# Overlapping weight-sum reductions with the prepare loop, rebuilding the attention projection matrix on chip, moving node-phase loads to the ScalarE queue, and clearing old semaphores by range

A Trainium2 kernel in raw Bass, reviewed for correctness before it was run.

## The reference

~~~python
import numpy as np
import jax
import jax.numpy as jnp
def _softmax(x, axis=-1):
    return jax.nn.softmax(x, axis=axis)
def _gelu(x):
    return jax.nn.gelu(x, approximate=True)
def _silu(x):
    return jax.nn.silu(x)
def _sigmoid(x):
    return jax.nn.sigmoid(x)
def _layernorm(x, axis=-1, eps=1e-05):
    m = jnp.mean(x, axis=axis, keepdims=True)
    v = jnp.var(x, axis=axis, keepdims=True)
    return (x - m) / jnp.sqrt(v + eps)
def _scatter_add(tgt, idx, src, axis=0):
    return tgt.at[idx].add(src)
def _segment_sum(src, seg, n):
    return jax.ops.segment_sum(src, seg, n)
kernel_name = 'mk_gnn_preln_d2_gnn_r8_046941'
def setup_inputs(seed: int=0):
    np.random.seed(seed)
    _w = jnp.asarray
    def _rec_inputs():
        import jax
        import jax.numpy as jnp
        _gk = jax.random.key(seed)
        x = -0.0002117 + 1 * jax.random.normal(jax.random.fold_in(_gk, 1), (6250, 256), jnp.float32)
        src = jax.random.randint(jax.random.fold_in(_gk, 2), (100000,), 0, 6250, jnp.int32)
        dst = jax.random.randint(jax.random.fold_in(_gk, 3), (100000,), 0, 6250, jnp.int32)
        _o = jnp.argsort(dst, stable=True)
        src = src[_o]
        dst = dst[_o]
        edge_attr_64 = 0.000279952 + 1.00013 * jax.random.normal(jax.random.fold_in(_gk, 11), (100000, 64), jnp.float32)
        return (x, src, dst, edge_attr_64)
    x, src, dst, edge_attr_64 = _rec_inputs()
    def _L0_gnn_setup():
        import jax, jax.numpy as jnp
        import numpy as np
        N = 12500
        E = 40000
        CIN = 256
        EDIM = 64
        EEMB = 256
        H = 1024
        LN_EPS = 1e-05
        def _ln(x, g, b):
            m = jnp.mean(x, axis=-1, keepdims=True)
            v = jnp.var(x, axis=-1, keepdims=True)
            return (x - m) * jax.lax.rsqrt(v + LN_EPS) * g + b
        key = jax.random.key(seed)
        ks = jax.random.split(key, 16)
        def w(k, i, o):
            return (jax.random.normal(k, (i, o), jnp.float32) / np.sqrt(i)).astype(jnp.float32)
        return {'x': jax.random.normal(ks[0], (N, CIN), jnp.float32), 'edge_index': jax.random.randint(ks[1], (2, E), 0, N, dtype=jnp.int64), 'edge_attr': jax.random.normal(ks[2], (E, EDIM), jnp.float32), 'eps': jnp.float32(0.0), 'ee_w1': w(ks[3], EDIM, EEMB), 'ee_b1': jnp.zeros((EEMB,), jnp.float32), 'ee_w2': w(ks[4], EEMB, CIN), 'ee_b2': jnp.zeros((CIN,), jnp.float32), 'w1': w(ks[5], CIN, H), 'b1': jnp.zeros((H,), jnp.float32), 'g1': jnp.ones((H,), jnp.float32), 'be1': jnp.zeros((H,), jnp.float32), 'w2': w(ks[6], H, H), 'b2': jnp.zeros((H,), jnp.float32), 'g2': jnp.ones((H,), jnp.float32), 'be2': jnp.zeros((H,), jnp.float32), 'w3': w(ks[7], H, CIN), 'b3': jnp.zeros((CIN,), jnp.float32), 'bn_g': jnp.ones((CIN,), jnp.float32), 'bn_b': jnp.zeros((CIN,), jnp.float32)}
    _L0_gnn_all = _L0_gnn_setup()
    _L0_gnn_in = {k: v for k, v in _L0_gnn_all.items() if k in ('eps', 'ee_w1', 'ee_b1', 'ee_w2', 'ee_b2', 'w1', 'b1', 'g1', 'be1', 'w2', 'b2', 'g2', 'be2', 'w3', 'b3', 'bn_g', 'bn_b')}
    del _L0_gnn_all
    def _L1_gnn_setup():
        import jax, jax.numpy as jnp
        import numpy as np
        N = 6250
        E = 100000
        F_IN = 256
        K = 8
        F_OUT = 32
        NEG_SLOPE = 0.2
        key = jax.random.key(seed)
        k1, k2, k3, k4, k5, k6 = jax.random.split(key, 6)
        x = jax.random.normal(k1, (N, F_IN), dtype=jnp.float32)
        edge_index = jax.random.randint(k2, (2, E), 0, N, dtype=jnp.int64)
        W = jax.random.normal(k3, (F_IN, K * F_OUT), dtype=jnp.float32) * (2.0 / (F_IN + K * F_OUT)) ** 0.5
        b = jax.random.uniform(k4, (K * F_OUT,), dtype=jnp.float32)
        a_src = jax.random.normal(k5, (1, K, F_OUT), dtype=jnp.float32) * (2.0 / (K * F_OUT + 1)) ** 0.5
        a_trg = jax.random.normal(k6, (1, K, F_OUT), dtype=jnp.float32) * (2.0 / (K * F_OUT + 1)) ** 0.5
        return {'x': x, 'edge_index': edge_index, 'W': W, 'b': b, 'a_src': a_src, 'a_trg': a_trg}
    _L1_gnn_all = _L1_gnn_setup()
    _L1_gnn_in = {k: v for k, v in _L1_gnn_all.items() if k in ('W', 'b', 'a_src', 'a_trg')}
    del _L1_gnn_all
    return {'x': x, 'src': src, 'dst': dst, 'edge_attr_64': edge_attr_64, 'L0_gnn_eps': _L0_gnn_in['eps'], 'L0_gnn_ee_w1': _L0_gnn_in['ee_w1'], 'L0_gnn_ee_b1': _L0_gnn_in['ee_b1'], 'L0_gnn_ee_w2': _L0_gnn_in['ee_w2'], 'L0_gnn_ee_b2': _L0_gnn_in['ee_b2'], 'L0_gnn_w1': _L0_gnn_in['w1'], 'L0_gnn_b1': _L0_gnn_in['b1'], 'L0_gnn_g1': _L0_gnn_in['g1'], 'L0_gnn_be1': _L0_gnn_in['be1'], 'L0_gnn_w2': _L0_gnn_in['w2'], 'L0_gnn_b2': _L0_gnn_in['b2'], 'L0_gnn_g2': _L0_gnn_in['g2'], 'L0_gnn_be2': _L0_gnn_in['be2'], 'L0_gnn_w3': _L0_gnn_in['w3'], 'L0_gnn_b3': _L0_gnn_in['b3'], 'L0_gnn_bn_g': _L0_gnn_in['bn_g'], 'L0_gnn_bn_b': _L0_gnn_in['bn_b'], 'L1_gnn_W': _L1_gnn_in['W'], 'L1_gnn_b': _L1_gnn_in['b'], 'L1_gnn_a_src': _L1_gnn_in['a_src'], 'L1_gnn_a_trg': _L1_gnn_in['a_trg']}
def reference(x, src, dst, edge_attr_64, L0_gnn_eps, L0_gnn_ee_w1, L0_gnn_ee_b1, L0_gnn_ee_w2, L0_gnn_ee_b2, L0_gnn_w1, L0_gnn_b1, L0_gnn_g1, L0_gnn_be1, L0_gnn_w2, L0_gnn_b2, L0_gnn_g2, L0_gnn_be2, L0_gnn_w3, L0_gnn_b3, L0_gnn_bn_g, L0_gnn_bn_b, L1_gnn_W, L1_gnn_b, L1_gnn_a_src, L1_gnn_a_trg):
    import jax
    import jax.numpy as jnp
    def _L0_gnn_ref(x, edge_index, edge_attr, eps, ee_w1, ee_b1, ee_w2, ee_b2, w1, b1, g1, be1, w2, b2, g2, be2, w3, b3, bn_g, bn_b):
        import jax, jax.numpy as jnp
        import numpy as np
        N = 12500
        E = 40000
        CIN = 256
        EDIM = 64
        EEMB = 256
        H = 1024
        LN_EPS = 1e-05
        def _ln(x, g, b):
            m = jnp.mean(x, axis=-1, keepdims=True)
            v = jnp.var(x, axis=-1, keepdims=True)
            return (x - m) * jax.lax.rsqrt(v + LN_EPS) * g + b
        n = x.shape[0]
        sl = jnp.arange(n, dtype=edge_index.dtype)
        ei = jnp.concatenate([edge_index, jnp.stack([sl, sl], axis=0)], axis=1)
        ea = jnp.concatenate([edge_attr, jnp.zeros((n, edge_attr.shape[1]), edge_attr.dtype)], axis=0)
        src, dst = (ei[0], ei[1])
        e = jax.nn.relu(ea @ ee_w1 + ee_b1) @ ee_w2 + ee_b2
        msg = x[src] + e
        agg = jax.ops.segment_sum(msg, dst, num_segments=n)
        h = (1.0 + eps) * x + agg
        h = jax.nn.relu(_ln(h @ w1 + b1, g1, be1))
        h = jax.nn.relu(_ln(h @ w2 + b2, g2, be2))
        y = h @ w3 + b3
        out = x + y
        out = _ln(out, bn_g, bn_b)
        return jax.nn.relu(out)
    def _L1_gnn_ref(x, edge_index, W, b, a_src, a_trg):
        import jax, jax.numpy as jnp
        import numpy as np
        N = 6250
        E = 100000
        F_IN = 256
        K = 8
        F_OUT = 32
        NEG_SLOPE = 0.2
        n = x.shape[0]
        loops = jnp.arange(n, dtype=edge_index.dtype)
        src = jnp.concatenate([edge_index[0], loops])
        trg = jnp.concatenate([edge_index[1], loops])
        h_prime = (x @ W + b).reshape(n, K, F_OUT)
        h_src = jnp.sum(h_prime * a_src, axis=2)
        h_trg = jnp.sum(h_prime * a_trg, axis=2)
        e = h_src[src] + h_trg[trg]
        e = jax.nn.leaky_relu(e, negative_slope=NEG_SLOPE)
        e = e - jnp.max(e)
        exp_e = jnp.exp(e)
        denom = jax.ops.segment_sum(exp_e, trg, num_segments=n)
        alpha = exp_e / (denom[trg] + 1e-10)
        msg = h_prime[src] * alpha[:, :, None]
        out = jax.ops.segment_sum(msg, trg, num_segments=n)
        return out.reshape(n, K * F_OUT)
    edge_index = jnp.stack([src, dst])
    h = jnp.maximum(_layernorm(x, axis=-1), 0.0)
    x = x + _L0_gnn_ref(h, edge_index, edge_attr_64, L0_gnn_eps, L0_gnn_ee_w1, L0_gnn_ee_b1, L0_gnn_ee_w2, L0_gnn_ee_b2, L0_gnn_w1, L0_gnn_b1, L0_gnn_g1, L0_gnn_be1, L0_gnn_w2, L0_gnn_b2, L0_gnn_g2, L0_gnn_be2, L0_gnn_w3, L0_gnn_b3, L0_gnn_bn_g, L0_gnn_bn_b)
    h = jnp.maximum(_layernorm(x, axis=-1), 0.0)
    x = x + _L1_gnn_ref(h, edge_index, L1_gnn_W, L1_gnn_b, L1_gnn_a_src, L1_gnn_a_trg)
    return x
_drawn_inputs = setup_inputs
def setup_inputs(seed=0):
    import zlib
    import numpy as np
    out = dict(_drawn_inputs(seed))
    spreads = {'L0_gnn_ee_b1': (0.0, 0.322),
     'L0_gnn_ee_b2': (0.0, 0.1),
     'L0_gnn_b1': (0.0, 2.0),
     'L0_gnn_g1': (1.0, 0.2),
     'L0_gnn_be1': (0.0, 0.285),
     'L0_gnn_b2': (0.0, 0.1),
     'L0_gnn_g2': (1.0, 0.2),
     'L0_gnn_be2': (0.0, 0.27),
     'L0_gnn_b3': (0.0, 0.1),
     'L0_gnn_bn_g': (1.0, 0.2),
     'L0_gnn_bn_b': (0.0, 0.1)}
    factors = {'L1_gnn_a_trg': 23.262, 'L1_gnn_a_src': 3.138}
    for name, (base, spread) in spreads.items():
        noise = np.random.default_rng([zlib.crc32(name.encode()), seed]).standard_normal(out[name].shape)
        drawn = base * np.exp(spread * noise) if base else spread * noise
        out[name] = jnp.asarray(drawn.astype(out[name].dtype))
    for name, factor in factors.items():
        out[name] = (out[name] * factor).astype(out[name].dtype)
    return out
~~~

## The kernel before

This version passed the check below.

Parts that the change does not touch are left out, as marked.

~~~python
from contextlib import ExitStack
import concourse.bass as bass
from concourse import mybir
F32, F16, I32, I16 = mybir.dt.float32, mybir.dt.float16, mybir.dt.int32, mybir.dt.int16
BF16 = mybir.dt.bfloat16
ALU = mybir.AluOpType
ACT = mybir.ActivationFunctionType
AX = mybir.AxisListType.X
PE, DVE = mybir.EngineType.PE, mybir.EngineType.DVE
P = 128
N, D, E, ED, H = 6250, 256, 100000, 64, 1024
TN = 125
NT = N // TN
CB = 4
BE = CB * P
RING = 4
NB = -(-E // (BE * RING)) * RING
NBP = NB + RING
NCH = NBP * CB
KH, KD = H // P, D // P
HEADS, HD = 8, 32
TW = D + HEADS
AW = D + 2 * HEADS
LN_EPS = 1e-5
SLOPE = 0.2
GUARD = 1e-10
WS = 64.0
PG = 5
XL = 10
FAR = -1.0e30
CAP = 87.0
def build(nc, t, out):
    with ExitStack() as ctx:
        keep = Memory(nc, ctx)
        dram = {
            "h0": nc.dram_tensor("h0_scratch", (N, D), F32, kind="Internal").ap(),
            "tab0": nc.dram_tensor("tab0_scratch", (N, 2 * D), F16, kind="Internal").ap(),
            "tab1": nc.dram_tensor("tab1_scratch", (N, TW), F32, kind="Internal").ap(),
            "x1": nc.dram_tensor("x1_scratch", (N, D), F32, kind="Internal").ap(),
            "sched": nc.dram_tensor("sched_scratch", (2, NBP + 4), I32, kind="Internal").ap(),
# ... lines 41 to 66 left out
class Memory:
    def __init__(self, nc, ctx):
        self.nc, self.ctx, self.sems = nc, ctx, []
    def sb(self, name, shape, dt):
        return self.ctx.enter_context(self.nc.sbuf_tensor(name, shape, dt))
    def ps(self, name, shape, dt=F32):
        return self.ctx.enter_context(self.nc.psum_tensor(name, shape, dt))
    def sem(self, name):
        self.sems.append(self.ctx.enter_context(self.nc.semaphore(name)))
        return self.sems[-1]
def prepare(nc, t, dram, sb):
    with ExitStack() as ctx:
# ... lines 79 to 182 left out
        def _(act):
            act.dma_start(b2bc[:], t["L0_gnn_ee_b2"].partition_broadcast(TN)).then_inc(ld_small, 16)
            act.dma_start(er[0:ED, :], t["L0_gnn_ee_w1"]).then_inc(ld_small, 16)
            act.dma_start(er[ED:2 * ED, :], t["L0_gnn_ee_w1"]).then_inc(ld_small, 16)
            act.dma_start(ebr[0:ED, :], t["L0_gnn_ee_w1"]).then_inc(ld_small, 16)
            act.dma_start(ebr[ED:ED + 2, :], t["L0_gnn_ee_b1"].partition_broadcast(2)).then_inc(ld_small, 16)
            act.dma_start(sb["epscol"][:], t["L0_gnn_eps"].partition_broadcast(P)).then_inc(ld_small, 16)
            def normalised(i, u):
                act.wait_ge(h0_stored[u], 16)
# ... lines 192 to 201 left out
            def high(i, u):
# ... lines 203 to 205 left out
                act.sem_inc(tb_stored[u], -16)
                act.activation(tb[:, u, :, 0:D], xall[:, bass.ds(i * PG, PG), :], ACT.Copy).then_inc(hi_ready, 1)
            for u in range(2):
                act.sem_inc(h0_stored[u], 16)
# ... lines 210 to 223 left out
            high(last, last % 2)
            act.wait_ge(ld_w, 48)
            act.activation(w3s[0], w3s[0], ACT.Copy, scale=WS).then_inc(act_chain, 1)
            act.wait_ge(wneg_ready, 1)
            act.sem_inc(wneg_ready, -1)
            for k, (raw, _, _) in enumerate(splits[:KD + KH // 2]):
                act.activation(raw, raw, ACT.Identity, bias=wneg[:, k:k + 1], scale=WS).then_inc(act_chain, 1)
            act.wait_ge(act_chain, KD + KH // 2 + 1)
            act.sem_inc(act_chain, -(KD + KH // 2 + 1))
            act.activation(w3s[1], w3s[0], ACT.Copy).then_inc(whi_ready, 1)
            for k, (raw, hi, _) in enumerate(splits):
                if k >= KD + KH // 2:
                    act.wait_ge(centred, 1)
                    act.sem_inc(centred, -1)
                act.activation(hi, raw, ACT.Copy).then_inc(whi_ready, 1)
            act.wait_ge(eb_split, 1)
            act.sem_inc(eb_split, -1)
# ... lines 241 to 243 left out
        def _(dve):
# ... lines 245 to 260 left out
            dve.sem_inc(dve_chain, -1)
            dve.tensor_scalar(sb["ident"][:], idiag[:], 0.0, None, ALU.is_equal).then_inc(dve_chain, 1)
            dve.wait_ge(dve_chain, 1)
            dve.sem_inc(dve_chain, -1)
# ... lines 265 to 278 left out
            dve.scalar_tensor_tensor(out=nmr[:], in0=mv[:, :, 0], scalar=-1.0, in1=rstd[:],
                                     op0=ALU.mult, op1=ALU.mult).then_inc(coef_ready, 1)
            dve.wait_ge(ld_small, 96)
            dve.tensor_scalar(sb["epscol"][:], sb["epscol"][:], 2.0, None, ALU.add).then_inc(dve_chain, 1)
            dve.wait_ge(dve_chain, 1)
            dve.sem_inc(dve_chain, -1)
# ... lines 285 to 289 left out
            dve.sem_inc(dve_chain, -1)
            dve.tensor_tensor(sb["ewb"][:], ebr[:], ebh[:], ALU.subtract).then_inc(dve_chain, 1)
            dve.wait_ge(dve_chain, 1)
            dve.sem_inc(dve_chain, -1)
# ... lines 294 to 296 left out
            for j in range(2):
                dve.tensor_reduce(ext[:, j:j + 1], drow[:, j, :], AX, ALU.min).then_inc(dve_chain, 1)
                dve.wait_ge(dve_chain, 1)
                dve.sem_inc(dve_chain, -1)
                dve.tensor_reduce(ext[:, 2 + j:3 + j], drow[:, j, :], AX, ALU.max).then_inc(dve_chain, 1)
                dve.wait_ge(dve_chain, 1)
                dve.sem_inc(dve_chain, -1)
            dve.tensor_tensor(cmp_[:], ext[:].unsqueeze(2).broadcast_to([half, 4, NT - 1]),
                              thr[0:half, :].unsqueeze(1).broadcast_to([half, 4, NT - 1]), ALU.is_ge).then_inc(dve_chain, 1)
            dve.wait_ge(dve_chain, 1)
            dve.sem_inc(dve_chain, -1)
            dve.tensor_reduce(tile[:], cmp_[:], AX, ALU.add).then_inc(dve_chain, 1)
            dve.wait_ge(dve_chain, 1)
            dve.sem_inc(dve_chain, -1)
            dve.tensor_copy(sched_sb[:, 0, :], tile[:, 0:2]).then_inc(dve_chain, 1)
            dve.wait_ge(dve_chain, 1)
            dve.sem_inc(dve_chain, -1)
            dve.tensor_scalar(sched_sb[:, 1, :], tile[:, 2:4], 1.0, None, ALU.add).then_inc(sched_ready, 1)
            def summed(i, u):
                dve.wait_ge(norm_ready, 1)
                dve.sem_inc(norm_ready, -1)
                dve.tensor_tensor(xall[:, bass.ds(i * PG, PG), :], h0[:, u], b2bc[:].unsqueeze(1).broadcast_to([TN, PG, D]),
                                  ALU.add).then_inc(t_ready, 1)
            def low(i, u):
                dve.wait_ge(hi_ready, 1)
                dve.sem_inc(hi_ready, -1)
                dve.tensor_tensor(tb[:, u, :, D:2 * D], xall[:, bass.ds(i * PG, PG), :], tb[:, u, :, 0:D],
                                  ALU.subtract).then_inc(tb_ready, 1)
            last = NT // PG - 1
            summed(0, 0)
            with dve.Fori(0, (last - 1) // 2) as i:
                for u in range(2):
                    summed(2 * i + u + 1, 1 - u)
                    low(2 * i + u, u)
            summed(last, last % 2)
            low(last - 1, (last - 1) % 2)
            low(last, last % 2)
            dve.wait_ge(ld_w, 48)
            w12 = flat[:, NT * D:NT * D + (KD + KH) * H].rearrange("p (k n) -> p k n", n=H)
            dve.tensor_reduce(wsum[:], w12, AX, ALU.add).then_inc(dve_chain, 1)
            dve.wait_ge(dve_chain, 1)
            dve.sem_inc(dve_chain, -1)
            dve.tensor_scalar(wneg[:], wsum[:], -WS / H, None, ALU.mult).then_inc(dve_chain, 1)
            dve.wait_ge(dve_chain, 1)
            dve.sem_inc(dve_chain, -1)
            dve.sem_inc(wneg_ready, 2)
            for raw, hi, lo in [w3s] + splits:
                dve.wait_ge(whi_ready, 1)
                dve.sem_inc(whi_ready, -1)
                dve.tensor_tensor(lo, raw, hi, ALU.subtract).then_inc(dve_chain, 1)
                dve.wait_ge(dve_chain, 1)
                dve.sem_inc(dve_chain, -1)
    return m.sems
def one_hot(dve, out, iota16, dsts, negbase, b, tile, passed=None):
    for k in range(CB):
        ins = dve.tensor_scalar(out[:, k, :], iota16[:], dsts[:, bass.ds(CB * (b + 1) + k, 1)],
                                negbase[:, bass.ds(tile, 1)], ALU.subtract, ALU.is_equal)
        if passed is not None and k == 0:
            ins.then_inc(passed, 1)
    return ins
def tiles_of(nc, engine, table, b, n):
    why = "the schedule counts the tile bounds that a dst has passed: 0 to NT - 1, and one more for ends"
    both = []
    for part, least in ((0, 0), (1, 1)):
        _, v = nc.values_load_multi_w_load_instructions(
            table[0:1, part, bass.ds(b + 1, n)], engines=[engine], min_val=least, max_val=NT - 1 + part,
            skip_runtime_bounds_check_because=why)
        both.append(v)
    return list(zip(*both))
def edges0(nc, t, dram, sb):
    with ExitStack() as ctx:
# ... lines 368 to 408 left out
        def _(sp):
            sp.dma_start(srcs[:], t["src_cols"]).then_inc(ld_idx, 16)
            sp.dma_start(table[:, :, 0:NBP + 1], dram["sched"][:, 0:NBP + 1].unsqueeze(0)).then_inc(ld_tab, 16)
            def load(b, s):
                eb = t["edge_t"][bass.ds(b, 1)].rearrange("a d e -> (a d) e")
# ... lines 414 to 436 left out
        def _(act):
# ... lines 438 to 444 left out
            zero = acc[:, NT * 3 // 4:NT, :].rearrange("p t c -> p (t c)")
            act.activation(zero, iota16[:, 0:1].broadcast_to([P, (NT - NT * 3 // 4) * 2 * D]), ACT.Copy, scale=0.0).then_inc(cleared, 1)
            with act.Fori(0, NB // RING) as i:
                for u in range(RING):
# ... lines 449 to 502 left out
        def _(dve):
            def low_parts(s):
                dve.wait_ge(ea_high, 2)
                dve.sem_inc(ea_high, -2)
                dve.tensor_tensor(eab[ED:P, s, :], ea[ED:P, s, :], eab[ED:P, s, :], ALU.subtract).then_inc(ea_split, 1)
            def add(s, lo):
                dve.wait_ge(chain_sem, 1)
# ... lines 510 to 523 left out
            def indices(b, s):
                dve.tensor_copy(idx[:, s, :], srcs[:, bass.ds(CB * b, CB)]).then_inc(idx_ready[s], 1)
            def main_hot(b, s, lo):
                one_hot(dve, hot[:, s], iota16, dsts, negbase, b, lo, chain_sem).then_inc(hot_ready, 1)
            def low_activations(s):
                dve.wait_ge(r_high, 1)
                dve.sem_inc(r_high, -1)
                dve.scalar_tensor_tensor(out=rl[:, s].rearrange("p k d -> p (k d)"), in0=mlp_ps[:, s].rearrange("p k d -> p (k d)"),
                                         scalar=0.0, in1=rh[:, s].rearrange("p k d -> p (k d)"),
                                         op0=ALU.max, op1=ALU.subtract).then_inc(r_split, 1)
            def advance(b, s, ring, lo, end, following):
                with dve.If(end > lo + 1):
# ... lines 536 to 580 left out
            lo, end = tiles_of(nc, DVE, table, NB - 1, 1)[0]
            add((NB - 1) % 2, lo)
            with dve.If(end > lo + 1):
                with dve.Fori(lo + 1, end) as x:
                    extra_hot(NB - 1, x)
                    add_extra(x)
def nodes(nc, t, dram, sb, stale):
    with ExitStack() as ctx:
        m = Memory(nc, ctx)
        acc, ident, lneps, epscol = sb["acc"], sb["ident"], sb["lneps"], sb["epscol"]
        w2e = m.sb("w2e", [P, KD, D], F32)
        waug = m.sb("waug", [P, KD, AW], F32)
        bcol = m.sb("bcol", [P, KD], F32)
        ones = m.sb("ones", [P, P], F32)
        zero = m.sb("zero", [P, 1], F32)
        eb1 = m.sb("eb1", [P, KD], F32)
        cols = {n: m.sb("c_" + n, [P, KH], F32) for n in ("b1", "g1", "be1", "b2", "g2", "be2")}
        csum = m.sb("csum", [P, 2], F32)
        bc = {n: m.sb("bc_" + n, [TN, D], F32) for n in ("ee_b2", "b3", "bn_g", "bn_b")}
        baug = m.sb("baug", [TN, AW], F32)
        hf = m.sb("hf", [TN, D], F32)
        u = m.sb("u", [TN, 2, D], F32)
        rr = m.sb("rr", [TN, 2, D], F32)
        rt = m.sb("rt", [P, KD, TN], F32)
        hh = m.sb("hh", [P, KD, TN], F16)
        hl = m.sb("hl", [P, KD, TN], F16)
        z = [m.sb(f"z{j}", [P, KH, TN], F32) for j in (1, 2)]
        a = [m.sb(f"a{j}", [P, KH, TN], F32) for j in (1, 2)]
        room = z[0][:].rearrange("p k n -> p (k n)")
        o1, o2 = KD * D, KD * (D + TN)
        wt = room[:, 0:o1].rearrange("p (k n) -> p k n", n=D)
# ... lines 612 to 670 left out
            with eng.Fori(0, (last - first) // 2) as pair:
                for k in range(2):
                    body(2 * pair + (first + k), k)
            for i in range(last, NT + 4):
                body(i, i % 2)
        def has(i, back, ahead=0):
            return not isinstance(i, int) or 0 <= i + ahead - back < NT
        block = ctx.enter_context(nc.Block())
        @block.sync
        def _(sp):
            sp.dma_start(w2e[:], t["L0_gnn_ee_w2"].rearrange("(k p) n -> p k n", p=P)).then_inc(ld, 16)
            sp.dma_start(waug[:, :, 0:D], t["L1_gnn_W"].rearrange("(k p) n -> p k n", p=P)).then_inc(ld, 16)
            sp.dma_start(wt, t["L1_gnn_W_t"].rearrange("(k p) n -> p k n", p=P)).then_inc(ld, 16)
            sp.dma_start(bcol[:], t["L1_gnn_b_cols"]).then_inc(ld, 16)
            sp.dma_start(eb1[:], t["L0_gnn_ee_b1_cols"]).then_inc(ld, 16)
            for n, c in cols.items():
                sp.dma_start(c[:], t[f"L0_gnn_{n}_cols"]).then_inc(ld, 16)
            for n, c in bc.items():
                sp.dma_start(c[:], t[f"L0_gnn_{n}"].partition_broadcast(TN)).then_inc(ld, 16)
            sp.dma_start(baug[:, 0:D], t["L1_gnn_b"].partition_broadcast(TN)).then_inc(ld, 16)
            def load_front(i):
                sp.dma_start(hf[:], one(h0_v, i)).then_inc(hf_ready, 16)
            load_front(0)
            sp.sem_inc(hx_free, 1)
            def body(i, p):
                if has(i, 0, 1):
                    sp.wait_ge(hf_free, 1)
                    sp.sem_inc(hf_free, -1)
                    load_front(i + 1)
                if has(i, 2):
                    sp.wait_ge(hx_free, 1)
                    sp.sem_inc(hx_free, -1)
                    sp.dma_start(hx[:, 0, :], one(h0_v, i - 2)).then_inc(hx_ready, 16)
                    sp.dma_start(hx[:, 1, :], one(x_v, i - 2)).then_inc(hx_ready, 16)
                if has(i, 3):
                    sp.wait_ge(x1_ready, 1)
                    sp.sem_inc(x1_ready, -1)
                    sp.dma_start(one(x1_v, i - 3), x1[:]).then_inc(x1_stored, 16)
                if has(i, 4):
                    sp.wait_ge(prow_ready, 1)
                    sp.sem_inc(prow_ready, -1)
                    sp.dma_start(one(tab_v, i - 4), prow[:, 0:TW]).then_inc(prow_stored, 16)
            bodies(sp, body)
            sp.wait_ge(x1_stored, 16)
            sp.wait_ge(prow_stored, 16)
        @block.gpsimd
        def _(pool):
            for old in stale:
                pool.sem_clear(old)
            pool.memset(zero[:], 0.0).then_inc(setup, 1)
            pool.memset(att, 0.0).then_inc(setup, 1)
            pool.wait_ge(setup, 2)
            pool.sem_inc(setup, -2)
            for h in range(HEADS):
                q = slice(HD * (h % 4), HD * (h % 4) + HD)
                for c, n in ((h, "L1_gnn_a_src"), (HEADS + h, "L1_gnn_a_trg")):
                    pool.dma_start(att[q, h // 4, c:c + 1], t[n][0, h, :].unsqueeze(1)).then_inc(ld_act, 16)
            def turnable(i, p):
                pool.tensor_copy(rr[:, p, :], acc[0:TN, bass.ds(i, 1), D:2 * D].rearrange("p a c -> p (a c)")).then_inc(rr_ready, 1)
            turnable(0, 0)
            turnable(1, 1)
            def body(i, p):
                if has(i, 0):
                    pool.wait_ge(rr_free, 1)
                    pool.sem_inc(rr_free, -1)
                if has(i, 0, 2):
                    turnable(i + 2, p)
                if has(i, 2):
                    pool.wait_ge(hx_ready, 32)
                    pool.sem_inc(hx_ready, -32)
                    pool.tensor_tensor(hx[:, 0, :], hx[:, 0, :], bc["b3"][:], ALU.add).then_inc(hb_ready, 1)
                if has(i, 1):
                    pool.wait_ge(acc_free, 1)
                    pool.sem_inc(acc_free, -1)
                    pool.tensor_copy(acc[0:TN, bass.ds(i - 1, 1), 0:TW].rearrange("p a c -> p (a c)"), zero[0:TN, :].broadcast_to([TN, TW]))
            pool.wait_ge(ready, 1)
            bodies(pool, body)
        @block.tensor
        def _(pe):
            pe.wait_ge(ld, 16 * (6 + len(cols) + len(bc)))
            pe.wait_ge(ld_act, 16 * 2 * HEADS)
            pe.wait_ge(setup_done, 1)
            pe.sem_inc(setup_done, -1)
            for j in range(KD):
                for k in range(KD):
                    pe.matmul(t_ps[:, 0, 2 * HEADS * j:2 * HEADS * (j + 1)], wt[:, k, j * P:(j + 1) * P], att[:, k, :],
                              start=(k == 0), stop=(k == KD - 1))
            for k in range(KD):
                pe.matmul(p_ps[:, 0:2 * HEADS], bcb[:, k, :], att[:, k, :], start=(k == 0), stop=(k == KD - 1))
            pe.matmul(y_ps[:, 0:KH], ones[:], cols["b1"][:], start=True, stop=True)
            pe.matmul(y_ps[:, KH:2 * KH], ones[:], cols["b2"][:], start=True, stop=True).then_inc(setup_ps, 1)
            def turn(i, p):
                pe.wait_ge(rr_ready, 1)
                pe.sem_inc(rr_ready, -1)
                for k in range(KD):
                    ins = pe.transpose(t_ps[:, k, :], rr[:, p, k * P:(k + 1) * P], ident[0:TN, 0:TN])
                ins.then_inc(t_done, 1)
            def products(out, hi, lo, whi, wlo, n, ks=None, rows=False):
                for k in ks or range(n):
                    for q, (x_, w_) in enumerate(((hi, whi), (lo, whi), (hi, wlo))):
                        lhs, rhs = (x_(k), w_(k)) if rows else (w_(k), x_(k))
                        ins = pe.matmul(out, lhs, rhs, start=(k == 0 and q == 0), stop=(k == n - 1 and q == 2))
                return ins
            def hidden(j, half, outputs, n, hi, lo, whi, wlo):
                for b in outputs:
                    f = slice((4 * half + b) * P, (4 * half + b + 1) * P)
# ... lines 777 to 780 left out
            def layer2(half, outputs, p):
                hidden(1, half, outputs, KH, lambda k: ah[0][:, p, k, :], lambda k: al[0][:, p, k, :], sb["w2h"], sb["w2l"])
            def output(ks):
                return products(y_ps[0:TN, 0:D], lambda k: ah[1][:, 0, k, :], lambda k: al[1][:, 0, k, :],
                                lambda k: sb["w3h"][:, k, :], lambda k: sb["w3l"][:, k, :], KH, ks, rows=True)
# ... lines 786 to 807 left out
            def body(i, p):
# ... lines 809 to 841 left out
                if has(i, 2):
                    pe.wait_ge(a_split[1], 1)
                    pe.sem_inc(a_split[1], -1)
                    pe.wait_ge(y_free, 1)
                    pe.sem_inc(y_free, -1)
                    output(range(KH // 2))
                if has(i, 0, 1):
                    make_h(i + 1, 1 - p)
                if has(i, 0, 2):
                    turn(i + 2, p)
                if has(i, 2):
                    output(range(KH // 2, KH)).then_inc(y_done, 1)
            bodies(pe, body)
        @block.scalar
        def _(act):
            act.wait_ge(ready, 1)
            def turned(i):
                act.wait_ge(t_done, 1)
                act.sem_inc(t_done, -1)
                for k in range(KD):
                    ins = act.activation(rt[:, k, :], t_ps[:, k, :], ACT.Identity, bias=eb1[:, k:k + 1])
                ins.then_inc(rt_ready, 1)
            def biased(j, b, half):
                act.wait_ge(z_done[j], 1)
                act.sem_inc(z_done[j], -1)
                for k in range(4 * half, 4 * half + 4):
                    ins = act.activation(z[j][:, k, :], z_ps[j][:, half, (k % 4) * TN:(k % 4 + 1) * TN], ACT.Identity,
                                         bias=cols[b][:, k:k + 1], scale=(1.0, 1.0 / WS)[j])
                if half:
                    ins.then_inc(z_ready[j], 1)
            def deviation(j):
# ... lines 873 to 906 left out
                if has(i, 0):
                    deviation(0)
                if has(i, 1):
                    biased(1, "b2", 0)
                if has(i, 3):
                    row_deviation(0)
                if has(i, 0):
                    activated(0, p, "g1", "be1")
                if has(i, 1):
                    biased(1, "b2", 1)
                if has(i, 3):
                    row_deviation(1)
            bodies(act, body)
        @block.vector
        def _(dve):
            dve.wait_ge(ld, 16 * (6 + len(cols) + len(bc)))
            dve.memset(ones[:], 1.0 / H).then_inc(chain_sem, 1)
            dve.wait_ge(chain_sem, 1)
            dve.sem_inc(chain_sem, -1)
            dve.tensor_scalar(eb1[:], eb1[:], 0.0, None, ALU.max).then_inc(chain_sem, 1)
            dve.wait_ge(chain_sem, 1)
            dve.sem_inc(chain_sem, -1)
            dve.tensor_copy(bcb, bcol[:].unsqueeze(2).broadcast_to([P, KD, TN])).then_inc(chain_sem, 1)
            dve.wait_ge(chain_sem, 1)
            dve.sem_inc(chain_sem, -1)
            dve.sem_inc(setup_done, 1)
            dve.wait_ge(setup_ps, 1)
            dve.sem_inc(setup_ps, -1)
            for j in range(KD):
                dve.tensor_copy(waug[:, j, D:AW], t_ps[:, 0, 2 * HEADS * j:2 * HEADS * (j + 1)]).then_inc(chain_sem, 1)
                dve.wait_ge(chain_sem, 1)
                dve.sem_inc(chain_sem, -1)
            dve.tensor_copy(baug[:, D:AW], p_ps[:, 0:2 * HEADS]).then_inc(chain_sem, 1)
            dve.wait_ge(chain_sem, 1)
            dve.sem_inc(chain_sem, -1)
            for j, n in ((0, "b1"), (1, "b2")):
                dve.tensor_reduce(csum[:, j:j + 1], y_ps[:, KH * j:KH * (j + 1)], AX, ALU.add).then_inc(chain_sem, 1)
                dve.wait_ge(chain_sem, 1)
                dve.sem_inc(chain_sem, -1)
                dve.tensor_scalar(cols[n][:], cols[n][:], csum[:, j:j + 1], None, ALU.subtract).then_inc(chain_sem, 1)
                dve.wait_ge(chain_sem, 1)
                dve.sem_inc(chain_sem, -1)
# ... lines 949 to 952 left out
            def front(i, p):
                dve.wait_ge(hf_ready, 16)
                dve.sem_inc(hf_ready, -16)
                dve.scalar_tensor_tensor(out=u[:, p, :], in0=hf[:], scalar=epscol[0:TN, :], in1=bc["ee_b2"][:],
                                         op0=ALU.mult, op1=ALU.add).then_inc(chain_sem, 1)
                dve.wait_ge(chain_sem, 1)
                dve.sem_inc(chain_sem, -1)
                dve.sem_inc(hf_free, 1)
                dve.tensor_tensor(u[:, p, :], u[:, p, :], acc[0:TN, bass.ds(i, 1), 0:D].rearrange("p a c -> p (a c)"), ALU.add).then_inc(chain_sem, 1)
                dve.wait_ge(chain_sem, 1)
                dve.sem_inc(chain_sem, -1)
                dve.sem_inc(acc_free, 1)
            def squares(j):
                dve.wait_ge(z_ready[j], 1)
                dve.sem_inc(z_ready[j], -1)
                dve.tensor_tensor(a[j][:], z[j][:], z[j][:], ALU.mult).then_inc(chain_sem, 1)
                dve.wait_ge(chain_sem, 1)
                dve.sem_inc(chain_sem, -1)
                dve.tensor_reduce(ssq[j][:], a[j][:].rearrange("p k n -> p n k"), AX, ALU.add).then_inc(chain_sem, 1)
                dve.wait_ge(chain_sem, 1)
                dve.sem_inc(chain_sem, -1)
                dve.sem_inc(ssq_ready[j], 1)
            def scaled(j, read=None):
                dve.wait_ge(sd_ready[j], 1)
                dve.sem_inc(sd_ready[j], -1)
# ... lines 978 to 981 left out
                dve.sem_inc(chain_sem, -1)
                dve.tensor_tensor(z[j][:], z[j][:], rstd[j][:].unsqueeze(1).broadcast_to([P, KH, TN]), ALU.mult).then_inc(zn_ready[j], 1)
            def low(j, slot):
                dve.wait_ge(ah_ready[j], 1)
                dve.sem_inc(ah_ready[j], -1)
                dve.tensor_tensor(al[j][:, slot], a[j][:], ah[j][:, slot], ALU.subtract).then_inc(chain_sem, 1)
                dve.wait_ge(chain_sem, 1)
                dve.sem_inc(chain_sem, -1)
# ... lines 990 to 1007 left out
            def body(i, p):
                if has(i, 0):
                    dve.wait_ge(hh_ready, 1)
                    dve.sem_inc(hh_ready, -1)
                    dve.scalar_tensor_tensor(out=hl[:], in0=h_ps, scalar=1.0 / WS, in1=hh[:],
                                             op0=ALU.mult, op1=ALU.subtract).then_inc(h_split, 1)
                if has(i, 1):
                    low(0, 1 - p)
# ... lines 1016 to 1028 left out
                if has(i, 3):
# ... lines 1030 to 1033 left out
                    dve.scalar_tensor_tensor(out=o[:], in0=y_ps[0:TN, 0:D], scalar=1.0 / WS, in1=hx[:, 0, :],
                                             op0=ALU.mult, op1=ALU.add).then_inc(chain_sem, 1)
                    dve.wait_ge(chain_sem, 1)
                    dve.sem_inc(chain_sem, -1)
# ... lines 1038 to 1043 left out
                if has(i, 3):
                    row_norm(0, o[:], o[:]).then_inc(chain_sem, 1)
                    dve.wait_ge(chain_sem, 1)
                    dve.sem_inc(chain_sem, -1)
                    dve.tensor_tensor(o[:], o[:], bc["bn_g"][:], ALU.mult).then_inc(chain_sem, 1)
                    dve.wait_ge(chain_sem, 1)
                    dve.sem_inc(chain_sem, -1)
                if has(i, 4):
# ... lines 1052 to 1061 left out
                    dve.sem_inc(prow_ready, 1)
                    dve.tensor_copy(sb["st"][0:TN, bass.ds(i - 4, 1), :].rearrange("p a c -> p (a c)"), prow[:, D:AW]).then_inc(st_kept, 1)
                if has(i, 3):
                    dve.tensor_tensor(o[:], o[:], bc["bn_b"][:], ALU.add).then_inc(chain_sem, 1)
                    dve.wait_ge(chain_sem, 1)
                    dve.sem_inc(chain_sem, -1)
# ... lines 1068 to 1396 left out
def finish(nc, t, dram, sb, smax, maxima, out):
    with ExitStack() as ctx:
# ... lines 1399 to 1408 left out
        FB = 5
# ... lines 1410 to 1422 left out
        def _(sp):
# ... lines 1424 to 1426 left out
            def load(i, s):
                sp.dma_start(hp[:, s], hp_v[:, bass.ds(i * FB, FB), 0:D]).then_inc(loaded[s], 16)
                sp.dma_start(x1[:, s], x1_v[:, bass.ds(i * FB, FB), :]).then_inc(loaded[s], 16)
            def store(i, s):
                sp.wait_ge(out_ready, 1)
                sp.sem_inc(out_ready, -1)
                sp.dma_start(out_v[:, bass.ds(i * FB, FB), :], acc[0:TN, bass.ds(i * FB, FB), 0:D]).then_inc(out_stored[s], 16)
            load(0, 0)
            load(1, 1)
# ... lines 1436 to 1440 left out
            for s in range(2):
                store(2 * last + s, s)
                sp.wait_ge(out_stored[s], 16 * (last + 1))
        @block.scalar
        def _(act):
# ... lines 1446 to 1460 left out
        def _(pool):
            pool.wait_ge(coef_ready, 1)
            with pool.Fori(0, NT // FB // 2) as i:
                for s in range(2):
# ... lines 1465 to 1467 left out
                    pool.tensor_tensor(h, h, p[:, bass.ds((2 * i + s) * FB, FB), :].unsqueeze(3).broadcast_to([TN, FB, HEADS, HD]),
                                       ALU.mult).then_inc(self_ready, 1)
        @block.vector
        def _(dve):
# ... lines 1472 to 1479 left out
            dve.sem_inc(chain_sem, -1)
            dve.tensor_tensor(c[:], st[0:TN, :, HEADS:2 * HEADS], smax[0:TN, :].unsqueeze(1).broadcast_to([TN, NT, HEADS]), ALU.add).then_inc(chain_sem, 1)
            dve.wait_ge(chain_sem, 1)
            dve.sem_inc(chain_sem, -1)
            leaky(dve, c[:], c[:]).then_inc(chain_sem, 1)
            dve.wait_ge(chain_sem, 1)
            dve.sem_inc(chain_sem, -1)
            dve.tensor_reduce(mx[:, 0:1], maxima[:].rearrange("p k h -> p (k h)"), AX, ALU.max).then_inc(chain_sem, 1)
            dve.wait_ge(chain_sem, 1)
            dve.sem_inc(chain_sem, -1)
            dve.tensor_reduce(mx[0:TN, 1:2], e[:].rearrange("p t h -> p (t h)"), AX, ALU.max).then_inc(chain_sem, 1)
            dve.wait_ge(chain_sem, 1)
            dve.sem_inc(chain_sem, -1)
# ... lines 1493 to 1495 left out
            dve.sem_inc(mx_ready, 1)
            dve.tensor_tensor(e[:], e[:], c[:], ALU.subtract).then_inc(chain_sem, 1)
            dve.wait_ge(chain_sem, 1)
            dve.sem_inc(chain_sem, -1)
            dve.sem_inc(exp_in, 1)
            dve.wait_ge(turned, 1)
            dve.sem_inc(turned, -1)
            dve.tensor_reduce(mrow[:], turn_ps[:], AX, ALU.max).then_inc(mrow_ready, 1)
            dve.wait_ge(top_done, 1)
            dve.sem_inc(top_done, -1)
            dve.tensor_copy(top[:], top_ps[:]).then_inc(chain_sem, 1)
            dve.wait_ge(chain_sem, 1)
            dve.sem_inc(chain_sem, -1)
            dve.tensor_scalar(c[:], c[:], top[0:TN, :], -1.0, ALU.subtract, ALU.mult).then_inc(chain_sem, 1)
            dve.wait_ge(chain_sem, 1)
            dve.sem_inc(chain_sem, -1)
            dve.tensor_scalar(c[:], c[:], CAP, None, ALU.min).then_inc(chain_sem, 1)
            dve.wait_ge(chain_sem, 1)
            dve.sem_inc(chain_sem, -1)
            dve.sem_inc(exp_in, 1)
            dve.wait_ge(exp_ready, 2)
            dve.sem_inc(exp_ready, -2)
            dve.scalar_tensor_tensor(out=g[:], in0=g[:], scalar=GUARD, in1=p[:], op0=ALU.mult, op1=ALU.add).then_inc(chain_sem, 1)
            dve.wait_ge(chain_sem, 1)
            dve.sem_inc(chain_sem, -1)
# ... lines 1521 to 1525 left out
            dve.sem_inc(chain_sem, -1)
            dve.tensor_tensor(p[:], p[:], g[:], ALU.mult).then_inc(chain_sem, 1)
            dve.wait_ge(chain_sem, 1)
            dve.sem_inc(chain_sem, -1)
            dve.sem_inc(coef_ready, 1)
            with dve.Fori(0, NT // FB // 2) as i:
                for s in range(2):
                    tiles = bass.ds((2 * i + s) * FB, FB)
                    a = acc[0:TN, tiles, 0:D]
                    a4 = a.rearrange("p t (h f) -> p t h f", h=HEADS)
                    dve.tensor_tensor(a4, a4, g[:, tiles, :].unsqueeze(3).broadcast_to([TN, FB, HEADS, HD]), ALU.mult).then_inc(chain_sem, 1)
                    dve.wait_ge(chain_sem, 1)
                    dve.sem_inc(chain_sem, -1)
                    dve.wait_ge(self_ready, 1)
                    dve.sem_inc(self_ready, -1)
                    dve.tensor_tensor(a, a, x1[:, s], ALU.add).then_inc(chain_sem, 1)
                    dve.wait_ge(chain_sem, 1)
                    dve.sem_inc(chain_sem, -1)
                    dve.tensor_tensor(a, a, hp[:, s], ALU.add).then_inc(out_ready, 1)
_PLAIN = ["x", "L0_gnn_eps", "L0_gnn_ee_w1", "L0_gnn_ee_b1", "L0_gnn_ee_w2", "L0_gnn_ee_b2", "L0_gnn_w1",
          "L0_gnn_w2", "L0_gnn_w3", "L0_gnn_b3", "L0_gnn_bn_g", "L0_gnn_bn_b", "L1_gnn_W", "L1_gnn_b",
          "L1_gnn_a_src", "L1_gnn_a_trg"]
_COLS = ["L0_gnn_b1", "L0_gnn_g1", "L0_gnn_be1", "L0_gnn_b2", "L0_gnn_g2", "L0_gnn_be2"]
def kernel(**inputs):
    import concourse.bacc as bacc
    import numpy as np
    from concourse.bass_utils import run_bass_kernel_spmd
    a = {n: np.ascontiguousarray(inputs[n]) for n in _PLAIN}
    a["L0_gnn_eps"] = a["L0_gnn_eps"].reshape(1)
    for n in _COLS:
        a[n + "_cols"] = np.ascontiguousarray(np.asarray(inputs[n]).reshape(KH, P).T)
    a["L0_gnn_ee_b1_cols"] = np.ascontiguousarray(np.asarray(inputs["L0_gnn_ee_b1"]).reshape(KD, P).T)
    a["L1_gnn_b_cols"] = np.ascontiguousarray(np.asarray(inputs["L1_gnn_b"]).reshape(KD, P).T)
    a["L1_gnn_W_t"] = np.ascontiguousarray(np.asarray(inputs["L1_gnn_W"]).T)
    pad = NBP * BE - E
    src = np.concatenate([np.asarray(inputs["src"]), np.zeros(pad, np.int32)])
    dst = np.concatenate([np.asarray(inputs["dst"]), np.full(pad, N, np.int32)])
    a["src_cols"] = np.ascontiguousarray(src.reshape(NCH, P).T)
    a["dst_cols"] = np.ascontiguousarray(np.concatenate([np.full(BE, N, np.int32), dst]).reshape(NCH + CB, P).T)
    a["dst_flat"] = dst
    ea = np.concatenate([np.asarray(inputs["edge_attr_64"]), np.zeros((pad, ED), np.float32)])
    a["edge_t"] = np.ascontiguousarray(ea.reshape(NBP, BE, ED).transpose(0, 2, 1))
    nc = bacc.Bacc("TRN2", target_bir_lowering=False, num_devices=1)
    t = {n: nc.dram_tensor(n, v.shape, mybir.dt.from_np(v.dtype), kind="ExternalInput").ap() for n, v in a.items()}
    out = nc.dram_tensor("out", (N, D), F32, kind="ExternalOutput").ap()
# ... lines 1571 to 1574 left out
~~~

## The change

The change shortens the set-up parts of the kernel. In `prepare`, the row sums of the two hidden-layer weights are taken three chunks at a time inside the existing VectorE loop, and the self-waits after the low-part subtractions go. In `nodes`, the block-diagonal attention matrix `att` is built from an iota mask and two column loads instead of a memset and sixteen small DMAs, and the bias and norm loads move to the ScalarE queue. The semaphores left over from `prepare` are cleared with one range clear at the end of the GpSimd program.

~~~diff
--- before.py
+++ after.py
@@ -322,19 +322,26 @@
                 dve.sem_inc(hi_ready, -1)
                 dve.tensor_tensor(tb[:, u, :, D:2 * D], xall[:, bass.ds(i * PG, PG), :], tb[:, u, :, 0:D],
                                   ALU.subtract).then_inc(tb_ready, 1)
             last = NT // PG - 1
+            w12 = flat[:, NT * D:NT * D + (KD + KH) * H].rearrange("p (k n) -> p k n", n=H)
+            pairs, each = (last - 1) // 2, 3
             summed(0, 0)
-            with dve.Fori(0, (last - 1) // 2) as i:
+            for u in range(2):
+                summed(u + 1, 1 - u)
+                low(u, u)
+            dve.wait_ge(ld_w, 48)
+            with dve.Fori(1, pairs) as i:
                 for u in range(2):
                     summed(2 * i + u + 1, 1 - u)
                     low(2 * i + u, u)
+                ks = bass.ds(each * (i - 1), each)
+                dve.tensor_reduce(wsum[:, ks], w12[:, ks, :], AX, ALU.add)
             summed(last, last % 2)
             low(last - 1, (last - 1) % 2)
             low(last, last % 2)
-            dve.wait_ge(ld_w, 48)
-            w12 = flat[:, NT * D:NT * D + (KD + KH) * H].rearrange("p (k n) -> p k n", n=H)
-            dve.tensor_reduce(wsum[:], w12, AX, ALU.add).then_inc(dve_chain, 1)
+            done = each * (pairs - 1)
+            dve.tensor_reduce(wsum[:, done:KD + KH], w12[:, done:KD + KH, :], AX, ALU.add).then_inc(dve_chain, 1)
             dve.wait_ge(dve_chain, 1)
             dve.sem_inc(dve_chain, -1)
             dve.tensor_scalar(wneg[:], wsum[:], -WS / H, None, ALU.mult).then_inc(dve_chain, 1)
             dve.wait_ge(dve_chain, 1)
@@ -342,12 +349,10 @@
             dve.sem_inc(wneg_ready, 2)
             for raw, hi, lo in [w3s] + splits:
                 dve.wait_ge(whi_ready, 1)
                 dve.sem_inc(whi_ready, -1)
-                dve.tensor_tensor(lo, raw, hi, ALU.subtract).then_inc(dve_chain, 1)
-                dve.wait_ge(dve_chain, 1)
-                dve.sem_inc(dve_chain, -1)
-    return m.sems
+                dve.tensor_tensor(lo, raw, hi, ALU.subtract)
+    return range(m.sems[0].num, m.sems[-1].num + 1)
 def one_hot(dve, out, iota16, dsts, negbase, b, tile, passed=None):
     for k in range(CB):
         ins = dve.tensor_scalar(out[:, k, :], iota16[:], dsts[:, bass.ds(CB * (b + 1) + k, 1)],
                                 negbase[:, bass.ds(tile, 1)], ALU.subtract, ALU.is_equal)
@@ -592,8 +597,11 @@
         waug = m.sb("waug", [P, KD, AW], F32)
         bcol = m.sb("bcol", [P, KD], F32)
         ones = m.sb("ones", [P, P], F32)
         zero = m.sb("zero", [P, 1], F32)
+        ihead = m.sb("ihead", [P, KD, HEADS], I32)
+        head = m.sb("head", [P, KD, HEADS], F32)
+        acol = m.sb("acol", [P, 2, KD], F32)
         eb1 = m.sb("eb1", [P, KD], F32)
         cols = {n: m.sb("c_" + n, [P, KH], F32) for n in ("b1", "g1", "be1", "b2", "g2", "be2")}
         csum = m.sb("csum", [P, 2], F32)
         bc = {n: m.sb("bc_" + n, [TN, D], F32) for n in ("ee_b2", "b3", "bn_g", "bn_b")}
@@ -682,12 +690,8 @@
             sp.dma_start(waug[:, :, 0:D], t["L1_gnn_W"].rearrange("(k p) n -> p k n", p=P)).then_inc(ld, 16)
             sp.dma_start(wt, t["L1_gnn_W_t"].rearrange("(k p) n -> p k n", p=P)).then_inc(ld, 16)
             sp.dma_start(bcol[:], t["L1_gnn_b_cols"]).then_inc(ld, 16)
             sp.dma_start(eb1[:], t["L0_gnn_ee_b1_cols"]).then_inc(ld, 16)
-            for n, c in cols.items():
-                sp.dma_start(c[:], t[f"L0_gnn_{n}_cols"]).then_inc(ld, 16)
-            for n, c in bc.items():
-                sp.dma_start(c[:], t[f"L0_gnn_{n}"].partition_broadcast(TN)).then_inc(ld, 16)
             sp.dma_start(baug[:, 0:D], t["L1_gnn_b"].partition_broadcast(TN)).then_inc(ld, 16)
             def load_front(i):
                 sp.dma_start(hf[:], one(h0_v, i)).then_inc(hf_ready, 16)
             load_front(0)
@@ -714,18 +718,11 @@
             sp.wait_ge(x1_stored, 16)
             sp.wait_ge(prow_stored, 16)
         @block.gpsimd
         def _(pool):
-            for old in stale:
-                pool.sem_clear(old)
             pool.memset(zero[:], 0.0).then_inc(setup, 1)
-            pool.memset(att, 0.0).then_inc(setup, 1)
+            pool.iota(ihead[:], [[P, KD], [-HD, HEADS]], base=0, channel_multiplier=1).then_inc(setup, 1)
             pool.wait_ge(setup, 2)
-            pool.sem_inc(setup, -2)
-            for h in range(HEADS):
-                q = slice(HD * (h % 4), HD * (h % 4) + HD)
-                for c, n in ((h, "L1_gnn_a_src"), (HEADS + h, "L1_gnn_a_trg")):
-                    pool.dma_start(att[q, h // 4, c:c + 1], t[n][0, h, :].unsqueeze(1)).then_inc(ld_act, 16)
             def turnable(i, p):
                 pool.tensor_copy(rr[:, p, :], acc[0:TN, bass.ds(i, 1), D:2 * D].rearrange("p a c -> p (a c)")).then_inc(rr_ready, 1)
             turnable(0, 0)
             turnable(1, 1)
@@ -744,12 +741,13 @@
                     pool.sem_inc(acc_free, -1)
                     pool.tensor_copy(acc[0:TN, bass.ds(i - 1, 1), 0:TW].rearrange("p a c -> p (a c)"), zero[0:TN, :].broadcast_to([TN, TW]))
             pool.wait_ge(ready, 1)
             bodies(pool, body)
+            pool.sem_clear(stale)
         @block.tensor
         def _(pe):
-            pe.wait_ge(ld, 16 * (6 + len(cols) + len(bc)))
-            pe.wait_ge(ld_act, 16 * 2 * HEADS)
+            pe.wait_ge(ld, 16 * 6)
+            pe.wait_ge(ld_act, 16 * (2 + len(cols) + len(bc)))
             pe.wait_ge(setup_done, 1)
             pe.sem_inc(setup_done, -1)
             for j in range(KD):
                 for k in range(KD):
@@ -853,8 +851,14 @@
                     output(range(KH // 2, KH)).then_inc(y_done, 1)
             bodies(pe, body)
         @block.scalar
         def _(act):
+            for c, n in enumerate(("L1_gnn_a_src", "L1_gnn_a_trg")):
+                act.dma_start(acol[:, c, :], t[n + "_cols"]).then_inc(ld_act, 16)
+            for n, c in cols.items():
+                act.dma_start(c[:], t[f"L0_gnn_{n}_cols"]).then_inc(ld_act, 16)
+            for n, c in bc.items():
+                act.dma_start(c[:], t[f"L0_gnn_{n}"].partition_broadcast(TN)).then_inc(ld_act, 16)
             act.wait_ge(ready, 1)
             def turned(i):
                 act.wait_ge(t_done, 1)
                 act.sem_inc(t_done, -1)
@@ -918,12 +922,25 @@
                     row_deviation(1)
             bodies(act, body)
         @block.vector
         def _(dve):
-            dve.wait_ge(ld, 16 * (6 + len(cols) + len(bc)))
             dve.memset(ones[:], 1.0 / H).then_inc(chain_sem, 1)
             dve.wait_ge(chain_sem, 1)
             dve.sem_inc(chain_sem, -1)
+            dve.wait_ge(setup, 2)
+            dve.tensor_scalar(head[:], ihead[:], 0.0, None, ALU.is_ge).then_inc(chain_sem, 1)
+            dve.wait_ge(chain_sem, 1)
+            dve.sem_inc(chain_sem, -1)
+            dve.scalar_tensor_tensor(out=head[:], in0=ihead[:], scalar=float(HD - 1), in1=head[:], op0=ALU.is_le, op1=ALU.mult).then_inc(chain_sem, 1)
+            dve.wait_ge(chain_sem, 1)
+            dve.sem_inc(chain_sem, -1)
+            dve.wait_ge(ld, 16 * 6)
+            dve.wait_ge(ld_act, 16 * (2 + len(cols) + len(bc)))
+            for c in range(2):
+                dve.tensor_tensor(att[:, :, c * HEADS:(c + 1) * HEADS], head[:],
+                                  acol[:, c, :].unsqueeze(2).broadcast_to([P, KD, HEADS]), ALU.mult).then_inc(chain_sem, 1)
+                dve.wait_ge(chain_sem, 1)
+                dve.sem_inc(chain_sem, -1)
             dve.tensor_scalar(eb1[:], eb1[:], 0.0, None, ALU.max).then_inc(chain_sem, 1)
             dve.wait_ge(chain_sem, 1)
             dve.sem_inc(chain_sem, -1)
             dve.tensor_copy(bcb, bcol[:].unsqueeze(2).broadcast_to([P, KD, TN])).then_inc(chain_sem, 1)
@@ -1542,16 +1559,17 @@
                     dve.wait_ge(chain_sem, 1)
                     dve.sem_inc(chain_sem, -1)
                     dve.tensor_tensor(a, a, hp[:, s], ALU.add).then_inc(out_ready, 1)
 _PLAIN = ["x", "L0_gnn_eps", "L0_gnn_ee_w1", "L0_gnn_ee_b1", "L0_gnn_ee_w2", "L0_gnn_ee_b2", "L0_gnn_w1",
-          "L0_gnn_w2", "L0_gnn_w3", "L0_gnn_b3", "L0_gnn_bn_g", "L0_gnn_bn_b", "L1_gnn_W", "L1_gnn_b",
-          "L1_gnn_a_src", "L1_gnn_a_trg"]
+          "L0_gnn_w2", "L0_gnn_w3", "L0_gnn_b3", "L0_gnn_bn_g", "L0_gnn_bn_b", "L1_gnn_W", "L1_gnn_b"]
 _COLS = ["L0_gnn_b1", "L0_gnn_g1", "L0_gnn_be1", "L0_gnn_b2", "L0_gnn_g2", "L0_gnn_be2"]
 def kernel(**inputs):
     import concourse.bacc as bacc
     import numpy as np
     from concourse.bass_utils import run_bass_kernel_spmd
     a = {n: np.ascontiguousarray(inputs[n]) for n in _PLAIN}
+    for n in ("L1_gnn_a_src", "L1_gnn_a_trg"):
+        a[n + "_cols"] = np.ascontiguousarray(np.asarray(inputs[n]).reshape(KD, P).T)
     a["L0_gnn_eps"] = a["L0_gnn_eps"].reshape(1)
     for n in _COLS:
         a[n + "_cols"] = np.ascontiguousarray(np.asarray(inputs[n]).reshape(KH, P).T)
     a["L0_gnn_ee_b1_cols"] = np.ascontiguousarray(np.asarray(inputs["L0_gnn_ee_b1"]).reshape(KD, P).T)
~~~

## The check

The check is the build for the chip, then a run in the instruction-level simulator with its race detector on. The run must end, and the outputs must be finite and agree with the reference within bounds. The ways it can end:

A. it passes
B. a data race: two accesses to the same memory (SBUF, PSUM or DRAM) that nothing orders, a PSUM bank conflict among them
C. a semaphore race: a wait that different increments can meet, or an increment or clear that is not ordered with a wait and can change what the wait sees
D. deadlock or hang: instructions wait on each other for ever, whether the build finds the cycle, the simulator stops, or the run times out
E. NaN or inf turns up in an output or on the way
F. wrong values: finite, but they differ from the reference by more than the check allows
G. a read of memory that was never written or still holds another tile's data, or an access out of bounds
H. the build refuses the kernel: no space, an operand or instruction that the hardware rules do not allow, or a check of the builder such as low-precision accumulation
I. the chip stops the program with an error

## The review, before the run

**Weight sums in `prepare`.**
- `last` is 9, so `pairs` is 4 and `Fori(1, pairs)` runs i = 1, 2, 3. `ks` covers 0–2, 3–5 and 6–8; `done` is 9 and the final reduce covers 9:10. All ten columns of `wsum` are written once.
- The peeled pair repeats old trip 0 exactly: `summed(1, 1)`, `low(0, 0)`, `summed(2, 0)`, `low(1, 1)`. Counts on `norm_ready`, `t_ready`, `hi_ready` and `tb_ready` do not change.
- The loop reduces carry no increment. The last reduce increments `dve_chain`, and VectorE retires in order, so that wait covers them. `one_hot` already relies on this for its unsignalled instructions.
- ScalarE scales raw w1 and w2 only after `wneg_ready`, which follows the sums. Its earlier in-place scaling touches only w3, outside `w12`.
- `dve.wait_ge(ld_w, 48)` now stands before most of the loop. It would deadlock only if the weight loads were issued behind stores that need later trips. The issuing code is not shown, so some doubt stays.

**Dropped chain waits on `lo`.**
- Each subtraction still waits for its own `whi_ready`, and the outputs are distinct.
- The last one reads raw weights in the region that `edges0` clears on ScalarE (`acc[:, NT * 3 // 4:NT, :]`). The end of the block must therefore drain VectorE; an all-engine barrier is a drain plus a wait, so this holds.

**Semaphore clear.**
- `prepare` is the first phase, so its ids should ascend without a gap, and the range then equals the old list.
- The clear moves from the start to the end of GpSimd's `nodes` program. Block boundaries still separate it from `prepare`'s waits and from any later reuse. It depends on `sem_clear` taking a range and on allocation order.

**Node loads.**
- SP keeps six `ld` DMAs: `w2e`, `waug`, `wt`, `bcol`, `eb1`, `baug`. The wait is 16 × 6 = 96.
- ScalarE issues 2 + 6 + 4 = 12, so `ld_act` reaches 192, which is what PE and VectorE wait for. Both are exact totals, so no partial set can satisfy them.
- ScalarE and GpSimd read `cols` and `bc` only after `ready`. VectorE raises it at the end of its set-up, after both waits.

**`att`.**
- The iota gives p + 128k − 32h. The two compares keep 0 to 31, which is head h's rows.
- `reshape(KD, P).T` puts a[128k + p] at [p, k], the same placement as the removed DMAs. The two multiplies fill all 16 columns, so dropping the memset leaves nothing unwritten. Multiplying by 0 or 1 is exact.
- `setup` reaches 2 from the memset and the iota. Nobody decrements it now, so GpSimd and VectorE can both wait on it safely.
- VectorE writes `att` with a wait after each multiply, then raises `setup_done`, which PE awaits before reading. `z[0]` is reused only after `ready`.
- The in-place `head` update has a wait before it and is elementwise. An int32 input with an fp32 immediate is safe: the Trainium skill (VectorE: DVE Perf Modes) says integer operands are converted and exact below 2^24.

**Space.** `ihead`, `head` and `acol` add 64 + 64 + 16 bytes per partition. The phase is heavily loaded: `acc` alone takes 102,400 bytes and the split weights about 49,000. An overflow cannot be excluded from what is shown, but 144 bytes is little.

**Least trusted place:** the earlier `ld_w` wait, then the range clear.

Chances: A 0.81, B 0.04, C 0.03, D 0.04, E 0.005, F 0.02, G 0.01, H 0.04, I 0.005.

Forecast: A

## The result

The version passed the check.

## Why

The check passed. The changed counts can be closed from the code; a few orderings rest on the run alone. No earlier try of this version is shown, and every slip below is not run.

**Columns of `wsum`.** `last` is 9, so `pairs` is 4 and `dve.Fori(1, pairs)` takes i = 1, 2, 3. `ks = bass.ds(each * (i - 1), each)` covers 0–2, 3–5 and 6–8, and `wsum[:, done:KD + KH]` covers column 9. With `each * i` columns 0–2 would stay unwritten, and the last trip would reach past column 9.

**Order of the sums.** The loop reduces carry no increment. The final reduce increments `dve_chain`, and VectorE works in order, so the wait before `wneg` covers all four. ScalarE scales its six raw chunks of w1 and w2 only after `act.wait_ge(wneg_ready, 1)`; it waits on `centred` for the other four, and the lines that raise `centred` are left out. Raising `wneg_ready` before the loop would let the scaling meet the sums.

**The earlier `ld_w` wait.** `dve.wait_ge(ld_w, 48)` now stands before three trips. The run ended, so nothing that the weight loads need comes from those trips. The lines that issue the loads are left out.

**Subtractions without waits.** Each `dve.tensor_tensor(lo, raw, hi, ALU.subtract)` has its own `whi_ready` wait and its own output. Later phases overwrite or read these tensors only past the end of the block, so the block's end must order them. The race detector reported nothing there.

**Building `att`.**
- The iota gives p + 128k − 32h, and the compares keep 0 to 31.
- `reshape(KD, P).T` puts element 128k + p at [p, k], so the mask and the column agree.
- The loop over `c` writes columns 0–7 and 8–15, so the removed memset is not missed.
- VectorE waits after each multiply and raises `setup_done` later; PE reads `att` only after `pe.wait_ge(setup_done, 1)`.

**`setup` with two waiters.** GpSimd and VectorE both wait for 2, and `pool.sem_inc(setup, -2)` is gone. Had it stayed, GpSimd could have taken the value down before VectorE saw it, leaving VectorE waiting for ever.

**Load counts.** SP keeps six loads on `ld`, which is 96. ScalarE issues 2 + 6 + 4 = 12 on `ld_act`, which is 192. Both waits ask for the whole total. The Trainium skill (DMA: Bandwidth & Descriptors) says that an intermediate value does not tell which bytes have landed, so a smaller wait would be unsafe even if the number were reached.

**Range clear.** `pool.sem_clear(stale)` now follows `bodies(pool, body)`, while other engines may still be in their own bodies. It is safe only if the range from `m.sems[0].num` to `m.sems[-1].num` holds no semaphore that `nodes` still uses.

**Not settled.** The semaphore numbers, the call that passes `stale`, the block's closing barrier and the space left in SBUF are not visible. The pass says that each held in this build, not by what margin.

## On a chip

The simulator pass does not show how a chip times the reduces and subtractions that carry no increment. The Trainium skill (VectorE: DVE Perf Modes) says that the pipeline drain does not make a read after a write on the same engine safe without a semaphore. Here `wsum` is read only after the wait on the last reduce, while the `lo` writes, none of which carries an increment now, rest on the end of the block, whose code is left out; no run on a chip is shown.

## The review in hindsight

The forecast was right. The deciding steps were the counts: the reduce columns 0–2, 3–5, 6–8 and 9, the totals of 96 and 192 on `ld` and `ld_act`, and the agreement of the iota mask with the `reshape(KD, P).T` layout. It also saw that removing the decrement of `setup` is what allows two waiters.

One step left a part unsaid. The review wrote "Block boundaries still separate it from `prepare`'s waits and from any later reuse." That names the phases before and after, but not `nodes` itself. The clear moved from the start to the end of the GpSimd program, where SP, PE, ScalarE and VectorE may still be waiting on semaphores of `nodes`, and a block boundary does not separate it from those. The old clears also stood inside `nodes`, beside the other engines' work, and that version passed; what the range can add is a number between the first and last semaphore of `prepare` that was not in the old list. The review met this with "its ids should ascend without a gap", named allocation order as something the clear depends on, and ranked the range clear among the least trusted places. The lines shown do not give the numbers, so it could not close the point.

The doubts over the `ld_w` wait and the space were fair, since the lines that would close them are left out.

## What to carry to other kernels

When one-time work is folded into a loop, list the slice of every trip and of the remainder, and check that they cover the range once. When loads move to another queue, recount the increments on both semaphores and make every reader wait for the whole total. When a second engine starts to wait on a semaphore, check that no one takes the value down before both have seen it. When a semaphore clear moves or becomes a range, compare its numbers with those that the same phase still uses.
